# A change to a kernel

A Trainium2 kernel in raw Bass. Each change is traced through the code before it is run; then its result is given, and at the end why.

## The inputs

The reference program's inputs, by name, type and shape:

~~~text
x: float32 [4, 2048, 512]
ctx_768: float32 [4, 77, 384]
L0_xattn_W_text: float32 [512, 512]
L0_xattn_b_text: float32 [512]
L0_xattn_W_audio: float32 [384, 512]
L0_xattn_b_audio: float32 [512]
L0_xattn_W_out: float32 [512, 512]
L0_xattn_b_out: float32 [512]
L0_xattn_g1: float32 [512]
L0_xattn_beta1: float32 [512]
L0_xattn_g2: float32 [512]
L0_xattn_beta2: float32 [512]
L0_xattn_g_out: float32 [512]
L0_xattn_beta_out: float32 [512]
~~~

## The kernel

This version passes the check below. Parts that the changes do not touch are left out, as marked.

~~~python
from contextlib import ExitStack
import concourse.bass as bass
from concourse import mybir
F32 = mybir.dt.float32
F32R = mybir.dt.float32r
ALU = mybir.AluOpType
ACT = mybir.ActivationFunctionType
AX_X = mybir.AxisListType.X
P = 128
EPS = 1e-5
def cross_attention(nc, x, ctx, w_text, b_text, w_audio, b_audio, w_out, b_out,
                    g1, beta1, g2, beta2, g_out, beta_out, out):
    B, L, D = x.shape
    _, S, DA = ctx.shape
    H = w_text.shape[1]
    KD, KA, KH = D // P, DA // P, H // P
    SCALE = float(H) ** -0.5
    assert D == H == 4 * P and DA % P == 0 and S < P
    T = 2
    ROWS = T * P
    STEPS = B * L // ROWS
    PER_BATCH = L // ROWS
    BS = B * S
    KEYS = [(at, min(P, BS - at)) for at in range(0, BS, P)]
    SW = S + 3
    LIN, NXBAR = S, S + 1
    YW = D - P
    WIDTH = [YW + SW] + [D - k * P + SW for k in range(1, KD)]
    OFFSET = [0, WIDTH[0] + P] + [WIDTH[0] + P + sum(WIDTH[1:k]) for k in range(2, KD)]
    DIAG0 = WIDTH[0]
    COLS = sum(WIDTH) + P
    SCORE_AT = [OFFSET[k] + WIDTH[k] - SW for k in range(KD)]
    with ExitStack() as stack:
        def sb(name, shape, dt=F32):
            return stack.enter_context(nc.sbuf_tensor(name, shape, dt))
        def sem(name):
            return stack.enter_context(nc.semaphore(name))
        psT = stack.enter_context(nc.psum_tensor("psT", [P, T, 512], F32))
        psA = stack.enter_context(nc.psum_tensor("psA", [P, T, 512], F32))
        psB = stack.enter_context(nc.psum_tensor("psB", [P, 512], F32))
        psE = stack.enter_context(nc.psum_tensor("psE", [P, 512], F32))
        psO = stack.enter_context(nc.psum_tensor("psO", [P, T, 512], F32))
        ident = sb("ident", [P, P])
        proj_hi = sb("proj_hi", [P, B, COLS], F32R)
        proj_lo = sb("proj_lo", [P, B, COLS], F32R)
        val_hi = sb("val_hi", [S, B, H], F32R)
        val_lo = sb("val_lo", [S, B, H], F32R)
        score_c = sb("score_c", [P, B, SW])
        score_d = sb("score_d", [P, B, S])
        gain = sb("gain", [P, H])
        shift = sb("shift", [P, H])
        neg_half = sb("neg_half", [P, 4])
        eps_sum = sb("eps_sum", [P, T])
        xs = sb("xs", [P, B, T, D])
        x_hi = sb("x_hi", [P, 2, T, D], F32R)
        x_lo = sb("x_lo", [P, 2, T, D], F32R)
# ... lines 57 to 67 left out
        prob_lo = sb("prob_lo", [S, 2, T * P], F32R)
        hid = sb("hid", [P, 2, T, H])
        sq_sum = sb("sq_sum", [P, B, T])
        var2 = sb("var2", [P, B, T])
        rstd2 = sb("rstd2", [P, B, T])
        shift2 = sb("shift2", [P, B, T])
# ... lines 74 to 134 stand in the diff
        proj_psum, sc_ready, quad_ready = sem("proj_psum"), sem("sc_ready"), sem("quad_ready")
        var_sum, var_ready, rstd_ready = sem("var_sum"), sem("var_ready"), sem("rstd_ready")
        logits_ready = sem("logits_ready")
        max_ready = sem("max_ready")
        prob_ready = sem("prob_ready")
        inv_ready, probT_psum = sem("inv_ready"), sem("probT_psum")
        prob_hi_ready, prob_lo_ready = sem("prob_hi_ready"), sem("prob_lo_ready")
        mix_psum, hid_ready, sq_ready = sem("mix_psum"), sem("hid_ready"), sem("sq_ready")
        var2_ready, rstd2_ready, shift2_ready = sem("var2_ready"), sem("rstd2_ready"), sem("shift2_ready")
# ... lines 144 to 150 stand in the diff
                    body(b, i, lambda lag: True)
            for b in range(B):
                body(b, STEPS // B, lambda lag, b=b: b - lag < 0)
        def wait_if_positive(eng, s, per, i, const):
            value = per * B * i + const
            if isinstance(i, int) and value <= 0:
                return
            eng.wait_ge(s, value)
# ... lines 159 to 173 stand in the diff
                        sp.dma_start(xs[:, b, t, :], src).then_inc(x_loaded[b][t], 16)
                if live(5):
                    q, j = (b - 5) % B, i + (b - 5) // B
                    wait_if_positive(sp, out_ready, T, i, T * (b - 5) + T)
                    dst = out[q, bass.ds(j * ROWS, ROWS), :].rearrange("(p t) d -> p t d", t=T)
                    sp.dma_start(dst, zs[:, q, :, :]).then_inc(out_stored[q], 16)
# ... lines 180 to 192 left out
        def _(pool):
# ... lines 194 to 202 left out
            for buf in (proj_hi, proj_lo):
                for k in range(KD):
                    at = SCORE_AT[k]
                    nc.gpsimd.memset(f32(buf[:, :, at + S:at + SW]), 0.0).then_inc(pool_own, 1)
            pool.wait_ge(pool_own, 3 + 2 * KD)
            for k in range(KD):
# ... lines 209 to 218 stand in the diff
            nc.gpsimd.tensor_scalar(gain[:], gain[:], float(H) ** 0.5, 0.0, ALU.mult, ALU.add).then_inc(gain_ready, 1)
            pool.wait_ge(gain_ready, 1)
            def body(b, i, live):
# ... lines 222 to 238 left out
                if live(4):
                    q = (b - 4) % B
                    for t in range(T):
                        wait_if_positive(pool, zg_ready, T, i, T * (b - 4) + t + 1)
                        nc.gpsimd.tensor_tensor(zs[:, q, t, :], zs[:, q, t, :], shift[:], ALU.add).then_inc(out_ready, 1)
# ... lines 244 to 304 stand in the diff
                nc.scalar.activation(x_hi[:, b % 2, t, :], psT[:, t, :], ACT.Copy).then_inc(x_hi_ready, 1)
            def square(b, i, t):
# ... lines 307 to 309 left out
                nc.scalar.activation(waste_act[:, t, :], hid[:, (b - 3) % 2, t, :], ACT.Square,
                                     bias=sc[:, q, t, NXBAR:NXBAR + 1],
                                     accum_out=sq_sum[:, q, t:t + 1]).then_inc(sq_ready, 1)
            def body(b, i, live):
# ... lines 314 to 333 left out
                if live(3):
# ... lines 335 to 337 left out
                    if not isinstance(stored, int) or stored > 0:
                        act.wait_ge(out_stored[q], 16 * stored)
# ... lines 340 to 345 stand in the diff
            own = [0]
            def link(ins):
# ... lines 348 to 458 stand in the diff
                                        ALU.subtract).then_inc(x_lo_ready, 1)
            def quadratic(b, i, t, lag):
                q = (b - lag) % B
                wait_if_positive(dve, proj_psum, T, i, T * (b - lag) + t + 1)
                nc.vector.tensor_tensor(sc[:, q, t, :], psA[:, t, YW:YW + SW], score_c[:, q, :], ALU.add).then_inc(sc_ready, 1)
                wait_if_positive(dve, quad_ready, T, i, T * (b - lag - 1) + t + 1)
                nc.vector.tensor_tensor_reduce(out=waste_dve[:, 2 * t, 0:YW], in0=psA[:, t, 0:YW], in1=xs[:, q, t, P:D],
                                               scale=1.0, scalar=0.0, op0=ALU.mult, op1=ALU.add,
                                               accum_out=quad_a[:, q, t:t + 1])
                wait_if_positive(dve, sc_ready, T, i, T * (b - lag) + t + 1)
                nc.vector.tensor_tensor_reduce(out=waste_dve[:, 2 * t + 1, 0:P], in0=psB[:, 0:P], in1=xs[:, q, t, 0:P],
                                               scale=1.0, scalar=sc[:, q, t, LIN:LIN + 1], op0=ALU.mult, op1=ALU.add,
                                               accum_out=quad_b[:, q, t:t + 1]).then_inc(quad_ready, 1)
# ... lines 472 to 477 left out
            def body(b, i, live):
# ... lines 479 to 505 left out
                if live(2):
                    wait_if_positive(dve, prob_hi_ready, 1, i, b - 1)
                    nc.vector.tensor_tensor(prob_lo[:, b % 2, :], psE[0:S, 0:T * P], f32(prob_hi[:, b % 2, :]),
# ... lines 509 to 544 stand in the diff
            pe.wait_ge(beta1_loaded, 16)
# ... lines 546 to 608 stand in the diff
                for n in range(first, first + count):
                    part, w, k = PASSES[n]
                    skip = 0 if k == 0 else (k - 1) * P
                    nc.tensor.matmul(psA[:, t, skip:YW + SW], part[:, par, t, k * P:(k + 1) * P],
                                     w[:, q, OFFSET[k]:OFFSET[k] + WIDTH[k]], start=(n == 0), stop=(n == len(PASSES) - 1))
            def project_diagonal(b, i, t):
                q, par = (b - 1) % B, (b - 1) % 2
                wait_if_positive(pe, quad_ready, T, i, T * (b - 1) + t)
                for n in range(3):
                    part, w, _ = PASSES[n]
                    last = nc.tensor.matmul(psB[:, 0:P], part[:, par, t, 0:P], w[:, q, DIAG0:DIAG0 + P],
# ... lines 620 to 626 stand in the diff
                    project(b, i, 0, 0, len(PASSES))
                    project_diagonal(b, i, 0)
# ... lines 629 to 632 left out
                if live(2):
                    wait_if_positive(pe, prob_ready, T, i, T * (b - 2) + T)
                    wait_if_positive(pe, prob_lo_ready, 1, i, b - 2)
                    for t in range(T):
                        last = nc.tensor.transpose(psE[0:S, t * P:(t + 1) * P], prob[:, b % 2, t, :], ident[:])
                    last.then_inc(probT_psum, 1)
                if live(1):
                    project(b, i, 1, half, len(PASSES) - half)
                    project_diagonal(b, i, 1)
# ... lines 642 to 647 stand in the diff
                            last = nc.tensor.matmul(psO[:, t, :], pr[:, b % 2, t * P:(t + 1) * P], v[:, q, :],
                                                    start=(n == 0), stop=(n == 2))
# ... lines 650 to 670 left out
~~~

## The check

Each version is built for the chip and then run in the instruction-level simulator with its race detector on. The run must end, and the outputs must be finite and agree with the reference within bounds. A version can fail by a data race, a semaphore race, a deadlock, NaN or inf, wrong values, a read of memory that it has not written, or a refusal by the build. The simulator fills memory that was never written with NaN and refuses most reads of bytes that still belong to an earlier tile.

## Change 1, to the kernel above

~~~diff
--- before.py
+++ after.py
@@ -74,61 +74,76 @@
         zs = sb("zs", [P, B, T, H])
         waste_dve = sb("waste_dve", [P, 4, H], mybir.dt.bfloat16)
         waste_act = sb("waste_act", [P, 2, H], mybir.dt.bfloat16)
-        wt = sb("wt", [P, KD, H])
-        wa = sb("wa", [P, KA, H])
-        wo = sb("wo", [P, KH, H])
-        cx = sb("cx", [S, B, DA])
-        cxT = sb("cxT", [P, KA, BS])
-        wtT = sb("wtT", [P, KH, D])
-        wgT = sb("wgT", [P, KH, D])
         vec_rows = sb("vec_rows", [4 * KH, P])
         vec_cols = sb("vec_cols", [P, 4 * KH])
         g1s = sb("g1s", [P, KH])
         bt_rows = sb("bt_rows", [P, H])
         beta1_rows = sb("beta1_rows", [P, H])
         bo_rows = sb("bo_rows", [P, H])
-        btT = sb("btT", [P, KH, P])
+        btT_hi = sb("btT_hi", [P, KH, P], F32R)
+        btT_lo = sb("btT_lo", [P, KH, P], F32R)
         beta1T = sb("beta1T", [P, KH, P])
         sums = sb("sums", [P, 16])
+        osums = sb("osums", [P, KH + 1])
         lin = sb("lin", [P, KD])
+        wa = sb("wa", [P, KA, H])
+        cxT = sb("cxT", [P, KA, BS])
         vT = sb("vT", [P, KH, BS])
-        osums = sb("osums", [P, KH + 1])
+        vT_hi = sb("vT_hi", [P, KH, BS], F32R)
+        vT_lo = sb("vT_lo", [P, KH, BS], F32R)
+        kg_hi = sb("kg_hi", [P, KH, BS], F32R)
+        kg_lo = sb("kg_lo", [P, KH, BS], F32R)
+        wo_hi = sb("wo_hi", [P, KH, H], F32R)
+        wo_lo = sb("wo_lo", [P, KH, H], F32R)
+        kvar = sb("kvar", [P, 4])
+        krstd = sb("krstd", [P, 4])
         room = [zs[:].rearrange("p b t h -> p (b t h)"), hid[:].rearrange("p c t h -> p (c t h)")]
         used = [0, 0]
         def borrow(where, n):
             used[where] += n
             assert used[where] <= room[where].shape[1]
             return room[where][:, used[where] - n:used[where]]
-        vbuf = borrow(0, B * H).rearrange("p (b h) -> p b h", b=B)[0:S]
+        values = borrow(0, B * H)
+        vbuf = values.rearrange("p (b h) -> p b h", b=B)[0:S]
+        cx = values[:, 0:B * DA].rearrange("p (b d) -> p b d", b=B)[0:S]
         kSq = borrow(0, KH * BS).rearrange("p (k n) -> p k n", k=KH)
         kSqSum = borrow(0, BS)
         kT = borrow(1, KH * BS).rearrange("p (k n) -> p k n", k=KH)
         mean_of = borrow(1, P)
         ones = borrow(1, P)
         diag = borrow(1, BS)
-        kvar = sb("kvar", [P, 4])
-        krstd = sb("krstd", [P, 4])
-        wt_loaded, wa_loaded, wo_loaded = sem("wt_loaded"), sem("wa_loaded"), sem("wo_loaded")
+        wt = xs[:, 0:2].rearrange("p b t d -> p (b t) d")
+        wo = xs[:, 2:4].rearrange("p b t d -> p (b t) d")
+        wtT_hi = x_hi[:].rearrange("p c t d -> p (c t) d")
+        wtT_lo = x_lo[:].rearrange("p c t d -> p (c t) d")
+        wt_loaded = [sem(f"wt_loaded{n}") for n in range(2)]
+        wa_loaded, wo_loaded = sem("wa_loaded"), sem("wo_loaded")
         ctx_loaded, vec_loaded = sem("ctx_loaded"), sem("vec_loaded")
         bt_loaded, beta1_loaded, bo_loaded = sem("bt_loaded"), sem("beta1_loaded"), sem("bo_loaded")
-        gs_loaded = sem("gs_loaded")
-        ident_ready, ones_ready = sem("ident_ready"), sem("ones_ready")
+        gs_loaded, t_copied = sem("gs_loaded"), sem("t_copied")
+        ident_ready, ones_ready, gain_ready = sem("ident_ready"), sem("ones_ready"), sem("gain_ready")
         cxT_psum, cxT_ready = sem("cxT_psum"), sem("cxT_ready")
         vec_psum, vec_ready = sem("vec_psum"), sem("vec_ready")
         g1s_ready = sem("g1s_ready")
-        vT_psum, vT_ready = sem("vT_psum"), sem("vT_ready")
-        wc_ready, wtT_psum, wtT_ready, wgT_ready = sem("wc_ready"), sem("wtT_psum"), sem("wtT_ready"), sem("wgT_ready")
-        bc_ready, rowsT_psum, rowsT_ready = sem("bc_ready"), sem("rowsT_psum"), sem("rowsT_ready")
+        vT_psum, vT_ready, vT_hi_ready, vT_lo_ready = sem("vT_psum"), sem("vT_ready"), sem("vT_hi_ready"), sem("vT_lo_ready")
+        wsum_act, wc_ready, wtT_psum = sem("wsum_act"), sem("wc_ready"), sem("wtT_psum")
+        wtT_hi_ready, wtT_lo_ready, lin_ready = sem("wtT_hi_ready"), sem("wtT_lo_ready"), sem("lin_ready")
+        bc_ready, rowsT_psum, rowsT_ready, btT_hi_ready = sem("bc_ready"), sem("rowsT_psum"), sem("rowsT_ready"), sem("btT_hi_ready")
         g_psum, g_hi, g_lo = sem("g_psum"), sem("g_hi"), sem("g_lo")
         mean_psum, kc_ready, ksq_ready, kvar_psum = sem("mean_psum"), sem("kc_ready"), sem("ksq_ready"), sem("kvar_psum")
+        ksqsum_ready, diag_ready, krows_psum = sem("ksqsum_ready"), sem("diag_ready"), sem("krows_psum")
         kvar_ready, krstd_ready, kn_ready, kT_ready = sem("kvar_ready"), sem("krstd_ready"), sem("kn_ready"), sem("kT_ready")
-        gain_ready, ksqsum_ready = sem("gain_ready"), sem("ksqsum_ready")
-        diag_ready, krows_psum = sem("diag_ready"), sem("krows_psum")
-        osums_ready, wo_ready, bo_ready = sem("osums_ready"), sem("wo_ready"), sem("bo_ready")
+        kg_hi_ready, kg_lo_ready = sem("kg_hi_ready"), sem("kg_lo_ready")
+        osums_ready, wo_hi_ready, wo_ready, bo_ready = sem("osums_ready"), sem("wo_hi_ready"), sem("wo_ready"), sem("bo_ready")
         val_psum, val_ready, val_hi_ready, val_lo_ready = sem("val_psum"), sem("val_ready"), sem("val_hi_ready"), sem("val_lo_ready")
         m_psum, m_hi, m_lo, cd_psum, cd_ready = sem("m_psum"), sem("m_hi"), sem("m_lo"), sem("cd_psum"), sem("cd_ready")
-        proj_ready0, extras_ready = sem("proj_ready0"), sem("extras_ready")
+        extras_ready, lin_hi_ready, lin_lo_ready = sem("extras_ready"), sem("lin_hi_ready"), sem("lin_lo_ready")
         dve_own, pool_own, act_own = sem("dve_own"), sem("pool_own"), sem("act_own")
+        W_BANK = (psT[:, 0], psT[:, 1], psO[:, 0], psO[:, 1])
+        V_BANK = (psA[:, 0], psA[:, 1], psB[:], psE[:])
+        VAL_BANK = (psB[:], psE[:], psB[:], psA[:, 1])
+        M_BANK = (psO[:, 0], psO[:, 1], psE[:], psB[:])
+        T_PARTS = [(0, DIAG0, P), (0, 0, YW)] + [(k, OFFSET[k], D - k * P) for k in range(1, KD)]
         x_loaded = [[sem(f"x_loaded{b}{t}") for t in range(T)] for b in range(B)]
         out_stored = [sem(f"out_stored{b}") for b in range(B)]
         xT_psum, x_hi_ready, x_lo_ready = sem("xT_psum"), sem("x_hi_ready"), sem("x_lo_ready")
@@ -144,7 +159,7 @@
         z_ready, zg_ready, out_ready = sem("z_ready"), sem("zg_ready"), sem("out_ready")
         f32 = lambda ap: ap.bitcast(F32)
         def pipeline(eng, body):
-            for b in range(B):
+            for b in range(1, B):
                 body(b, 0, lambda lag, b=b: b - lag >= 0)
             with eng.Fori(1, STEPS // B) as i:
                 for b in range(B):
@@ -159,15 +174,25 @@
         block = stack.enter_context(nc.Block())
         @block.sync
         def _(sp):
-            sp.dma_start(wt[:], w_text.rearrange("(k p) h -> p k h", p=P)).then_inc(wt_loaded, 16)
+            sp.dma_start(cx, ctx.rearrange("b s d -> s b d")).then_inc(ctx_loaded, 16)
+            wt_rows = w_text.rearrange("(k p) h -> p k h", p=P)
+            for n in range(2):
+                sp.dma_start(wt[:, 2 * n:2 * n + 2, :], wt_rows[:, 2 * n:2 * n + 2, :]).then_inc(wt_loaded[n], 16)
             sp.dma_start(wa[:], w_audio.rearrange("(k p) h -> p k h", p=P)).then_inc(wa_loaded, 16)
-            sp.dma_start(wo[:], w_out.rearrange("(k p) h -> p k h", p=P)).then_inc(wo_loaded, 16)
-            for n, row in enumerate((bo_rows,)):
-                sp.dma_start(row[:], b_out.rearrange("(a h) -> a h", a=1).to_broadcast([P, H])).then_inc(bo_loaded, 16)
-            sp.dma_start(gain[:], g_out.rearrange("(a h) -> a h", a=1).to_broadcast([P, H])).then_inc(gs_loaded, 16)
-            sp.dma_start(shift[:], beta_out.rearrange("(a h) -> a h", a=1).to_broadcast([P, H])).then_inc(gs_loaded, 16)
+            sp.dma_start(wo, w_out.rearrange("(k p) h -> p k h", p=P)).then_inc(wo_loaded, 16)
             def body(b, i, live):
                 if live(0):
+                    if isinstance(i, int) and i == 0:
+                        if b == 0:
+                            sp.wait_ge(wtT_psum, KH)
+                            sp.wait_ge(lin_ready, KD)
+                        if b == 2:
+                            for part, (k, at, n) in enumerate(T_PARTS):
+                                for buf, made in ((proj_hi, g_hi), (proj_lo, g_lo)):
+                                    sp.wait_ge(made, part + 1)
+                                    one = f32(buf[:, 0:1, at:at + n])
+                                    sp.dma_start(f32(buf[:, 1:B, at:at + n]), one.to_broadcast([P, B - 1, n])).then_inc(t_copied, 16)
+                            sp.wait_ge(wo_ready, KH)
                     for t in range(T):
                         wait_if_positive(sp, hid_ready, T, i, T * (b - B) + t + 1)
                         src = x[b, bass.ds(i * ROWS, ROWS), :].rearrange("(p t) d -> p t d", t=T)[:, t, :]
@@ -209,10 +234,10 @@
                 at = SCORE_AT[k] + NXBAR
                 nc.gpsimd.memset(f32(proj_hi[:, :, at:at + 1]), -1.0 / D).then_inc(extras_ready, 1)
             pool.wait_ge(osums_ready, 1)
-            nc.gpsimd.tensor_scalar(bo_rows[:], bo_rows[:], osums[:, KH:KH + 1], 0.0, ALU.add, ALU.add).then_inc(bo_ready, 1)
-            pool.wait_ge(pool_own, 3 + 2 * KD)
-            for k in range(KH):
-                nc.gpsimd.tensor_scalar(wo[:, k, :], wo[:, k, :], osums[:, k:k + 1], 0.0, ALU.add, ALU.add).then_inc(wo_ready, 1)
+            nc.gpsimd.tensor_scalar(bo_rows[:], bo_rows[:], 1.0, osums[:, KH:KH + 1], ALU.mult, ALU.add).then_inc(bo_ready, 1)
+            for k in range(KH):
+                pool.wait_ge(vT_hi_ready, k + 1)
+                nc.gpsimd.tensor_tensor(vT_lo[:, k, :], vT[:, k, :], f32(vT_hi[:, k, :]), ALU.subtract).then_inc(vT_lo_ready, 1)
             pool.wait_ge(kvar_ready, 1)
             nc.gpsimd.tensor_tensor(krstd[:, 0:3], kvar[:, 0:3], neg_half[:, 0:3], ALU.pow).then_inc(krstd_ready, 1)
             pool.wait_ge(gs_loaded, 32)
@@ -244,61 +269,80 @@
             pipeline(pool, body)
         @block.scalar
         def _(act):
-            act.dma_start(cx[:], ctx.rearrange("b s d -> s b d")).then_inc(ctx_loaded, 16)
             for n, v in enumerate((g1, g2, beta2, b_audio)):
                 act.dma_start(vec_rows[n * KH:(n + 1) * KH, :], v.rearrange("(k p) -> k p", p=P)).then_inc(vec_loaded, 16)
-            act.dma_start(bt_rows[:], b_text.rearrange("(a h) -> a h", a=1).to_broadcast([P, H])).then_inc(bt_loaded, 16)
-            act.dma_start(beta1_rows[:], beta1.rearrange("(a h) -> a h", a=1).to_broadcast([P, H])).then_inc(beta1_loaded, 16)
+            def load_row(row, v, loaded):
+                act.dma_start(row[:], v.rearrange("(a h) -> a h", a=1).to_broadcast([P, H])).then_inc(loaded, 16)
+            load_row(bt_rows, b_text, bt_loaded)
+            act.wait_ge(ones_ready, 1)
+            nc.scalar.activation(waste_act[:, 0, 0:1], mean_of[:, 0:1], ACT.Exp).then_inc(act_own, 1)
             for k in range(KA):
                 act.wait_ge(cxT_psum, k + 1)
-                nc.scalar.activation(cxT[:, k, :], (psA[:, 0], psA[:, 1], psB)[k][:, 0:BS], ACT.Copy).then_inc(cxT_ready, 1)
+                nc.scalar.activation(cxT[:, k, :], V_BANK[k][:, 0:BS], ACT.Copy).then_inc(cxT_ready, 1)
+            load_row(beta1_rows, beta1, beta1_loaded)
+            load_row(bo_rows, b_out, bo_loaded)
+            load_row(gain, g_out, gs_loaded)
+            load_row(shift, beta_out, gs_loaded)
+            for n, k in enumerate((1, 3)):
+                act.wait_ge(wt_loaded[n], 16)
+                act.wait_ge(act_own, n + 1)
+                nc.scalar.activation(waste_act[:, 0, :], wt[:, k, :], ACT.Copy, scale=-1.0 / H,
+                                     accum_out=sums[:, k:k + 1]).then_inc(act_own, 1)
+                wsum_done = n + 2
+            for k in range(KH):
+                act.wait_ge(wtT_psum, k + 1)
+                nc.scalar.activation(wtT_hi[:, k, :], W_BANK[k], ACT.Copy).then_inc(wtT_hi_ready, 1)
             act.wait_ge(vec_ready, 1)
             for k in range(KH):
                 act.wait_ge(vT_psum, k + 1)
-                nc.scalar.activation(vT[:, k, :], (psT[:, 0], psT[:, 1], psO[:, 0], psO[:, 1])[k][:, 0:BS], ACT.Identity,
+                nc.scalar.activation(vT[:, k, :], V_BANK[k][:, 0:BS], ACT.Identity,
                                      bias=vec_cols[:, 3 * KH + k:3 * KH + k + 1]).then_inc(vT_ready, 1)
             act.wait_ge(wo_loaded, 16)
             act.wait_ge(bo_loaded, 16)
             for k in range(KH + 1):
                 row = wo[:, k, :] if k < KH else bo_rows[:]
-                if k >= 2:
-                    act.wait_ge(act_own, k - 1)
+                act.wait_ge(act_own, wsum_done + max(k - 1, 0))
                 last = nc.scalar.activation(waste_act[:, k % 2, :], row, ACT.Copy, scale=-1.0 / H, accum_out=osums[:, k:k + 1])
                 last.then_inc(act_own if k < KH else osums_ready, 1)
-            act.wait_ge(g1s_ready, 1)
-            for k in range(KH):
-                act.wait_ge(wtT_ready, k + 1)
-                nc.scalar.activation(wgT[:, k, :], wtT[:, k, :], ACT.Copy, scale=g1s[:, k:k + 1]).then_inc(wgT_ready, 1)
+            def t_hi(parts):
+                for k, at, n in parts:
+                    act.wait_ge(g_psum, k + 1)
+                    if k == 0:
+                        skip = 0 if at == DIAG0 else P
+                        nc.scalar.activation(proj_hi[:, 0, at:at + n], W_BANK[k][:, skip:skip + n], ACT.Copy,
+                                             scale=(1.0 if at == DIAG0 else 2.0) / H).then_inc(g_hi, 1)
+                    else:
+                        last = nc.scalar.activation(proj_hi[:, 0, at:at + P], W_BANK[k][:, 0:P], ACT.Copy, scale=1.0 / H)
+                        if n > P:
+                            last = nc.scalar.activation(proj_hi[:, 0, at + P:at + n], W_BANK[k][:, P:n], ACT.Copy, scale=2.0 / H)
+                        last.then_inc(g_hi, 1)
+            t_hi(T_PARTS[0:2])
+            for k in range(KH):
+                act.wait_ge(kc_ready, k + 1)
+                nc.scalar.activation(kSq[:, k, :], kT[:, k, :], ACT.Square).then_inc(ksq_ready, 1)
+            t_hi(T_PARTS[2:])
             act.wait_ge(rowsT_psum, 1)
-            for k in range(KH):
-                nc.scalar.activation(btT[:, k, :], psB[:, k * P:(k + 1) * P], ACT.Copy, scale=g1s[:, k:k + 1])
+            nc.scalar.activation(btT_hi[:], psB[:], ACT.Copy).then_inc(btT_hi_ready, 1)
             act.wait_ge(rowsT_psum, 2)
             nc.scalar.activation(beta1T[:], psE[:], ACT.Copy, scale=SCALE).then_inc(rowsT_ready, 1)
-            for k in range(KH):
-                act.wait_ge(kc_ready, k + 1)
-                nc.scalar.activation(kSq[:, k, :], kT[:, k, :], ACT.Square).then_inc(ksq_ready, 1)
-            for k in range(KD):
-                act.wait_ge(g_psum, k + 1)
-                src = (psA[:, 0], psA[:, 1], psO[:, 0], psO[:, 1])[k]
-                at = DIAG0 if k == 0 else OFFSET[k]
-                last = nc.scalar.activation(proj_hi[:, 0, at:at + P], src[:, 0:P], ACT.Copy, scale=1.0 / H)
-                if k < KD - 1:
-                    n = D - (k + 1) * P
-                    at = 0 if k == 0 else OFFSET[k] + P
-                    last = nc.scalar.activation(proj_hi[:, 0, at:at + n], src[:, P:P + n], ACT.Copy, scale=2.0 / H)
-                last.then_inc(g_hi, 1)
-            for b in range(B):
+            def value_hi(b):
                 act.wait_ge(val_ready, b + 1)
                 nc.scalar.activation(val_hi[:, b, :], vbuf[:, b, :], ACT.Copy).then_inc(val_hi_ready, 1)
             for k in range(KH):
                 act.wait_ge(kn_ready, k + 1)
                 nc.scalar.activation(kT[:, k, :], kT[:, k, :], ACT.Identity,
                                      bias=vec_cols[:, 2 * KH + k:2 * KH + k + 1]).then_inc(kT_ready, 1)
+                if k >= 1:
+                    act.wait_ge(kT_ready, k)
+                    nc.scalar.activation(kg_hi[:, k - 1, :], kT[:, k - 1, :], ACT.Copy, scale=g1s[:, k - 1:k]).then_inc(kg_hi_ready, 1)
+            act.wait_ge(kT_ready, KH)
+            nc.scalar.activation(kg_hi[:, KH - 1, :], kT[:, KH - 1, :], ACT.Copy, scale=g1s[:, KH - 1:KH]).then_inc(kg_hi_ready, 1)
+            for b in range(3):
+                value_hi(b)
             for k in range(KD):
                 act.wait_ge(m_psum, k + 1)
-                src = (psA[:, 0], psA[:, 1], psO[:, 0], psO[:, 1])[k]
                 nc.scalar.activation(proj_hi[:, :, SCORE_AT[k]:SCORE_AT[k] + S],
-                                     src[:, 0:BS].rearrange("p (b s) -> p b s", b=B), ACT.Copy).then_inc(m_hi, 1)
+                                     M_BANK[k][:, 0:BS].rearrange("p (b s) -> p b s", b=B), ACT.Copy).then_inc(m_hi, 1)
             def hi_part(b, i, t):
                 wait_if_positive(act, xT_psum, T, i, T * b + t + 1)
                 wait_if_positive(act, proj_psum, T, i, T * (b - 2) + t + 1)
@@ -340,6 +384,9 @@
                     for t in range(T):
                         nc.scalar.activation(zs[:, q, t, :], hid[:, (b - 3) % 2, t, :], ACT.Identity,
                                              bias=shift2[:, q, t:t + 1], scale=rstd2[:, q, t:t + 1]).then_inc(z_ready, 1)
+            for t in range(T):
+                hi_part(0, 0, t)
+            value_hi(3)
             pipeline(act, body)
         @block.vector
         def _(dve):
@@ -348,111 +395,124 @@
                 own[0] += 1
                 ins.then_inc(dve_own, 1)
                 dve.wait_ge(dve_own, own[0])
-            dve.wait_ge(wt_loaded, 16)
-            link(nc.vector.reduce_sum(sums[:, 0:KD], wt[:], axis=AX_X))
-            link(nc.vector.tensor_scalar(sums[:, 0:KD], sums[:, 0:KD], -1.0 / H, None, ALU.mult))
-            for k in range(KD):
+            for n in range(2):
+                k = 2 * n
+                dve.wait_ge(wt_loaded[n], 16)
+                link(nc.vector.reduce_sum(sums[:, 8 + k:9 + k], wt[:, k, :], axis=AX_X))
+                link(nc.vector.tensor_scalar(sums[:, k:k + 1], sums[:, 8 + k:9 + k], -1.0 / H, None, ALU.mult))
                 nc.vector.tensor_scalar(wt[:, k, :], wt[:, k, :], sums[:, k:k + 1], None, ALU.add).then_inc(wc_ready, 1)
+                dve.wait_ge(act_own, n + 2)
+                nc.vector.tensor_scalar(wt[:, k + 1, :], wt[:, k + 1, :], sums[:, k + 1:k + 2], None, ALU.add).then_inc(wc_ready, 1)
             dve.wait_ge(vec_psum, 1)
             nc.vector.tensor_copy(vec_cols[:], psE[:, 0:4 * KH]).then_inc(vec_ready, 1)
             dve.wait_ge(vec_ready, 1)
             nc.vector.tensor_scalar(g1s[:], vec_cols[:, 0:KH], SCALE, None, ALU.mult).then_inc(g1s_ready, 1)
+            for k in range(KH):
+                dve.wait_ge(wtT_hi_ready, k + 1)
+                nc.vector.tensor_tensor(wtT_lo[:, k, :], W_BANK[k], f32(wtT_hi[:, k, :]), ALU.subtract).then_inc(wtT_lo_ready, 1)
             dve.wait_ge(bt_loaded, 16)
             link(nc.vector.reduce_sum(sums[:, 4:5], bt_rows[:], axis=AX_X))
-            link(nc.vector.tensor_scalar(sums[:, 4:5], sums[:, 4:5], -1.0 / H, None, ALU.mult))
-            nc.vector.tensor_scalar(bt_rows[:], bt_rows[:], sums[:, 4:5], None, ALU.add).then_inc(bc_ready, 1)
-            for k in range(KH):
-                dve.wait_ge(wtT_psum, k + 1)
-                src = (psA[:, 0], psA[:, 1], psO[:, 0], psO[:, 1])[k]
-                if k >= 2:
-                    dve.wait_ge(vT_ready, k + 1)
-                nc.vector.tensor_copy(wtT[:, k, :], src).then_inc(wtT_ready, 1)
+            link(nc.vector.tensor_scalar(sums[:, 5:6], sums[:, 4:5], -1.0 / H, None, ALU.mult))
+            nc.vector.tensor_scalar(bt_rows[:], bt_rows[:], sums[:, 5:6], None, ALU.add).then_inc(bc_ready, 1)
             dve.wait_ge(bc_ready, 1)
             dve.wait_ge(wc_ready, KD)
-            nc.vector.tensor_tensor_reduce(out=waste_dve[:, 3, :], in0=bt_rows[:], in1=bt_rows[:], scale=1.0 / H, scalar=EPS,
-                                           op0=ALU.mult, op1=ALU.add, accum_out=sums[:, 5:6]).then_inc(dve_own, 1)
             for k in range(KD):
-                if k == KD - 1:
-                    dve.wait_ge(dve_own, own[0] + 1)
-                nc.vector.tensor_tensor_reduce(out=waste_dve[:, (k + 3) % 3 if k < 3 else 3, :], in0=wt[:, k, :], in1=bt_rows[:],
-                                               scale=2.0 / H, scalar=0.0,
-                                               op0=ALU.mult, op1=ALU.add, accum_out=lin[:, k:k + 1]).then_inc(dve_own, 1)
-            own[0] += 1 + KD
-            dve.wait_ge(dve_own, own[0])
+                nc.vector.tensor_tensor_reduce(out=waste_dve[:, k, :], in0=wt[:, k, :], in1=bt_rows[:], scale=2.0 / H, scalar=0.0,
+                                               op0=ALU.mult, op1=ALU.add, accum_out=lin[:, k:k + 1]).then_inc(lin_ready, 1)
+            for k in range(KH):
+                dve.wait_ge(vT_ready, k + 1)
+                nc.vector.tensor_copy(vT_hi[:, k, :], vT[:, k, :]).then_inc(vT_hi_ready, 1)
+            dve.wait_ge(lin_ready, KD)
+            nc.vector.tensor_tensor_reduce(out=waste_dve[:, 0, :], in0=bt_rows[:], in1=bt_rows[:], scale=1.0 / H, scalar=EPS,
+                                           op0=ALU.mult, op1=ALU.add, accum_out=sums[:, 6:7]).then_inc(dve_own, 1)
+            own[0] += 1
             dve.wait_ge(extras_ready, 1 + KD)
-            for b in range(B):
-                nc.vector.tensor_copy(score_c[:, b, LIN:LIN + 1], sums[:, 5:6])
             for k in range(KD):
                 at = SCORE_AT[k] + LIN
-                for b in range(B):
-                    last = nc.vector.tensor_copy(proj_hi[:, b, at:at + 1], lin[:, k:k + 1])
-            link(last)
+                nc.vector.tensor_copy(proj_hi[:, :, at], lin[:, k:k + 1].to_broadcast([P, B])).then_inc(lin_hi_ready, 1)
+            dve.wait_ge(dve_own, own[0])
+            nc.vector.tensor_copy(score_c[:, :, LIN], sums[:, 6:7].to_broadcast([P, B]))
+            dve.wait_ge(lin_hi_ready, KD)
             for k in range(KD):
                 at = SCORE_AT[k] + LIN
-                for b in range(B):
-                    last = nc.vector.tensor_tensor(proj_lo[:, b, at:at + 1], lin[:, k:k + 1],
-                                                   f32(proj_hi[:, b, at:at + 1]), ALU.subtract)
+                nc.vector.tensor_tensor(proj_lo[:, :, at], lin[:, k:k + 1].to_broadcast([P, B]),
+                                        f32(proj_hi[:, :, at]), ALU.subtract).then_inc(lin_lo_ready, 1)
+            def t_lo(parts):
+                for part, (k, at, n) in parts:
+                    dve.wait_ge(g_hi, max(part + 1, 2))
+                    if k == 0:
+                        skip = 0 if at == DIAG0 else P
+                        nc.vector.scalar_tensor_tensor(proj_lo[:, 0, at:at + n], W_BANK[k][:, skip:skip + n],
+                                                       (1.0 if at == DIAG0 else 2.0) / H, f32(proj_hi[:, 0, at:at + n]),
+                                                       ALU.mult, ALU.subtract).then_inc(g_lo, 1)
+                    else:
+                        last = nc.vector.scalar_tensor_tensor(proj_lo[:, 0, at:at + P], W_BANK[k][:, 0:P], 1.0 / H,
+                                                              f32(proj_hi[:, 0, at:at + P]), ALU.mult, ALU.subtract)
+                        if n > P:
+                            last = nc.vector.scalar_tensor_tensor(proj_lo[:, 0, at + P:at + n], W_BANK[k][:, P:n], 2.0 / H,
+                                                                  f32(proj_hi[:, 0, at + P:at + n]), ALU.mult, ALU.subtract)
+                        last.then_inc(g_lo, 1)
+            t_lo(list(enumerate(T_PARTS))[0:2])
             dve.wait_ge(mean_psum, 1)
             for k in range(KH):
-                nc.vector.tensor_tensor(kT[:, k, :], vT[:, k, :], psT[:, 0, 0:BS], ALU.subtract).then_inc(kc_ready, 1)
+                nc.vector.tensor_tensor(kT[:, k, :], vT[:, k, :], psA[:, 0, 0:BS], ALU.subtract).then_inc(kc_ready, 1)
             for k in range(1, KH):
                 dve.wait_ge(ksq_ready, k + 1)
                 if k > 1:
                     dve.wait_ge(ksqsum_ready, k - 1)
                 nc.vector.tensor_tensor(kSqSum, kSq[:, 0, :] if k == 1 else kSqSum, kSq[:, k, :], ALU.add).then_inc(ksqsum_ready, 1)
-            for k in range(KD):
-                dve.wait_ge(g_hi, k + 1)
-                src = (psA[:, 0], psA[:, 1], psO[:, 0], psO[:, 1])[k]
-                at = DIAG0 if k == 0 else OFFSET[k]
-                last = nc.vector.scalar_tensor_tensor(proj_lo[:, 0, at:at + P], src[:, 0:P], 1.0 / H,
-                                                      f32(proj_hi[:, 0, at:at + P]), ALU.mult, ALU.subtract)
-                if k < KD - 1:
-                    n = D - (k + 1) * P
-                    at = 0 if k == 0 else OFFSET[k] + P
-                    last = nc.vector.scalar_tensor_tensor(proj_lo[:, 0, at:at + n], src[:, P:P + n], 2.0 / H,
-                                                          f32(proj_hi[:, 0, at:at + n]), ALU.mult, ALU.subtract)
-                last.then_inc(g_lo, 1)
-            dve.wait_ge(kvar_psum, 1)
             link(nc.vector.memset(kvar[:], 1.0))
-            for n, (at, w) in enumerate(KEYS):
-                last = nc.vector.tensor_scalar(kvar[0:w, n:n + 1], psT[0:w, 1, n:n + 1], EPS, None, ALU.add)
-            last.then_inc(kvar_ready, 1)
+            dve.wait_ge(osums_ready, 1)
+            for k in range(KH):
+                nc.vector.tensor_scalar(wo_hi[:, k, :], wo[:, k, :], osums[:, k:k + 1], None, ALU.add).then_inc(wo_hi_ready, 1)
+                if k == 1:
+                    dve.wait_ge(kvar_psum, 1)
+                    for n, (at, w) in enumerate(KEYS):
+                        last = nc.vector.tensor_scalar(kvar[0:w, n:n + 1], psA[0:w, 1, n:n + 1], EPS, None, ALU.add)
+                    last.then_inc(kvar_ready, 1)
+                if k >= 1:
+                    dve.wait_ge(wo_hi_ready, k)
+                    nc.vector.scalar_tensor_tensor(wo_lo[:, k - 1, :], wo[:, k - 1, :], osums[:, k - 1:k], f32(wo_hi[:, k - 1, :]),
+                                                   ALU.add, ALU.subtract).then_inc(wo_ready, 1)
+            dve.wait_ge(wo_hi_ready, KH)
+            nc.vector.scalar_tensor_tensor(wo_lo[:, KH - 1, :], wo[:, KH - 1, :], osums[:, KH - 1:KH], f32(wo_hi[:, KH - 1, :]),
+                                           ALU.add, ALU.subtract).then_inc(wo_ready, 1)
             dve.wait_ge(krstd_ready, 1)
             for n, (at, w) in enumerate(KEYS):
                 last = nc.vector.tensor_scalar(diag[0:w, at:at + w], ident[0:w, 0:w], krstd[0:w, n:n + 1], None, ALU.mult)
             last.then_inc(diag_ready, 1)
-            for b in range(B):
+            t_lo(list(enumerate(T_PARTS))[2:])
+            dve.wait_ge(btT_hi_ready, 1)
+            nc.vector.tensor_tensor(btT_lo[:], psB[:].rearrange("p (k m) -> p k m", k=KH), f32(btT_hi[:]), ALU.subtract).then_inc(rowsT_ready, 1)
+            dve.wait_ge(krows_psum, 1)
+            for k in range(KH):
+                nc.vector.scalar_tensor_tensor(kT[:, k, :], kT[:, k, :], vec_cols[:, KH + k:KH + k + 1], psA[:, 0, 0:BS],
+                                               ALU.mult, ALU.mult).then_inc(kn_ready, 1)
+            def value(b):
                 dve.wait_ge(val_psum, b + 1)
-                if b == 0:
-                    dve.wait_ge(bo_ready, 1)
-                src = (psB, psE)[b % 2]
-                nc.vector.tensor_tensor(vbuf[:, b, :], src[0:S, :], bo_rows[0:S, :], ALU.add).then_inc(val_ready, 1)
-                if b == 0:
-                    dve.wait_ge(krows_psum, 1)
-                    for k in range(KH):
-                        nc.vector.scalar_tensor_tensor(kT[:, k, :], kT[:, k, :], vec_cols[:, KH + k:KH + k + 1], psT[:, 0, 0:BS],
-                                                       ALU.mult, ALU.mult).then_inc(kn_ready, 1)
-            dve.wait_ge(g_hi, KD)
-            dve.wait_ge(g_lo, KD)
-            for buf in (proj_hi, proj_lo):
-                for at, n in [(0, YW), (DIAG0, P)] + [(OFFSET[k], D - k * P) for k in range(1, KD)]:
-                    for b in range(1, B):
-                        last = nc.vector.tensor_copy(buf[:, b, at:at + n], f32(buf[:, 0, at:at + n]))
-            for b in range(B):
+                nc.vector.tensor_tensor(vbuf[:, b, :], VAL_BANK[b][0:S, :], bo_rows[0:S, :], ALU.add).then_inc(val_ready, 1)
+            def value_lo(b):
                 dve.wait_ge(val_hi_ready, b + 1)
                 nc.vector.tensor_tensor(val_lo[:, b, :], vbuf[:, b, :], f32(val_hi[:, b, :]), ALU.subtract).then_inc(val_lo_ready, 1)
+            dve.wait_ge(bo_ready, 1)
+            value(0)
+            for k in range(KH):
+                dve.wait_ge(kg_hi_ready, k + 1)
+                nc.vector.scalar_tensor_tensor(kg_lo[:, k, :], kT[:, k, :], g1s[:, k:k + 1], f32(kg_hi[:, k, :]),
+                                               ALU.mult, ALU.subtract).then_inc(kg_lo_ready, 1)
+            value(1)
+            value(2)
             dve.wait_ge(cd_psum, 1)
-            nc.vector.tensor_copy(score_c[:, :, 0:S], psT[:, 0, 0:BS].rearrange("p (b s) -> p b s", b=B))
+            nc.vector.tensor_copy(score_d[:], psA[:, 1, 0:BS].rearrange("p (b s) -> p b s", b=B)).then_inc(cd_ready, 1)
             dve.wait_ge(cd_psum, 2)
-            nc.vector.tensor_copy(score_d[:], psT[:, 1, 0:BS].rearrange("p (b s) -> p b s", b=B)).then_inc(cd_ready, 1)
+            nc.vector.tensor_copy(score_c[:, :, 0:S], psA[:, 0, 0:BS].rearrange("p (b s) -> p b s", b=B)).then_inc(cd_ready, 1)
+            for b in range(3):
+                value_lo(b)
             for k in range(KD):
                 dve.wait_ge(m_hi, k + 1)
-                src = (psA[:, 0], psA[:, 1], psO[:, 0], psO[:, 1])[k]
                 dst = slice(SCORE_AT[k], SCORE_AT[k] + S)
-                nc.vector.tensor_tensor(proj_lo[:, :, dst], src[:, 0:BS].rearrange("p (b s) -> p b s", b=B),
+                nc.vector.tensor_tensor(proj_lo[:, :, dst], M_BANK[k][:, 0:BS].rearrange("p (b s) -> p b s", b=B),
                                         f32(proj_hi[:, :, dst]), ALU.subtract).then_inc(m_lo, 1)
-            dve.wait_ge(m_lo, KD)
-            dve.wait_ge(cd_ready, 1)
             def lo_part(b, i, t):
                 wait_if_positive(dve, x_hi_ready, T, i, T * b + t + 1)
                 nc.vector.tensor_tensor(x_lo[:, b % 2, t, :], psT[:, t, :], f32(x_hi[:, b % 2, t, :]),
@@ -509,36 +569,59 @@
                                             ALU.subtract).then_inc(prob_lo_ready, 1)
                 if live(0):
                     lo_part(b, i, 1)
+            lo_part(0, 0, 0)
+            value(3)
+            lo_part(0, 0, 1)
+            value_lo(3)
+            dve.wait_ge(cd_ready, 2)
             pipeline(dve, body)
         @block.tensor
         def _(pe):
+            def parts3(a_hi, a_lo, b_hi, b_lo):
+                return (a_hi, b_hi), (a_hi, b_lo), (a_lo, b_hi)
             pe.wait_ge(ident_ready, 1)
             pe.wait_ge(ctx_loaded, 16)
             for k in range(KA):
                 for b in range(B):
-                    last = nc.tensor.transpose((psA[:, 0], psA[:, 1], psB)[k][:, b * S:(b + 1) * S],
-                                               cx[:, b, k * P:(k + 1) * P], ident[0:S, 0:S])
+                    last = nc.tensor.transpose(V_BANK[k][:, b * S:(b + 1) * S], cx[:, b, k * P:(k + 1) * P], ident[0:S, 0:S])
                 last.then_inc(cxT_psum, 1)
+            for j in range(KD):
+                pe.wait_ge(wc_ready, j + 1)
+                for k in range(KH):
+                    last = nc.tensor.transpose(W_BANK[k][:, j * P:(j + 1) * P], wt[:, j, k * P:(k + 1) * P], ident[:])
+                    if j == KD - 1:
+                        last.then_inc(wtT_psum, 1)
             pe.wait_ge(vec_loaded, 64)
             nc.tensor.transpose(psE[:, 0:4 * KH], vec_rows[:], ident[0:4 * KH, 0:4 * KH]).then_inc(vec_psum, 1)
             pe.wait_ge(wa_loaded, 16)
             pe.wait_ge(cxT_ready, KA)
             for k in range(KH):
-                dst = (psT[:, 0], psT[:, 1], psO[:, 0], psO[:, 1])[k]
+                if k == KH - 1:
+                    pe.wait_ge(vec_ready, 1)
                 for j in range(KA):
-                    last = nc.tensor.matmul(dst[:, 0:BS], wa[:, j, k * P:(k + 1) * P], cxT[:, j, :],
+                    last = nc.tensor.matmul(V_BANK[k][:, 0:BS], wa[:, j, k * P:(k + 1) * P], cxT[:, j, :],
                                             start=(j == 0), stop=(j == KA - 1))
                 last.then_inc(vT_psum, 1)
-            pe.wait_ge(wc_ready, KD)
-            for k in range(KH):
-                if k >= 2:
-                    pe.wait_ge(vT_ready, k + 1)
-                dst = (psA[:, 0], psA[:, 1], psO[:, 0], psO[:, 1])[k]
-                for j in range(KD):
-                    last = nc.tensor.transpose(dst[:, j * P:(j + 1) * P], wt[:, j, k * P:(k + 1) * P], ident[:])
-                last.then_inc(wtT_psum, 1)
+            def gram(k):
+                passes = [(h, a, w) for h in range(KH) for a, w in parts3(wtT_hi, wtT_lo, wtT_hi, wtT_lo)]
+                for n, (h, a, w) in enumerate(passes):
+                    last = nc.tensor.matmul(W_BANK[k][:, 0:D - k * P], a[:, h, k * P:(k + 1) * P], w[:, h, k * P:D],
+                                            start=(n == 0), stop=(n == len(passes) - 1))
+                last.then_inc(g_psum, 1)
+            pe.wait_ge(wtT_lo_ready, KH)
+            gram(0)
+            pe.wait_ge(ones_ready, 2)
+            pe.wait_ge(vT_ready, KH)
+            for k in range(KH):
+                last = nc.tensor.matmul(psA[:, 0, 0:BS], mean_of, vT[:, k, :], start=(k == 0), stop=(k == KH - 1))
+            last.then_inc(mean_psum, 1)
+            for k in range(1, KD):
+                gram(k)
+            pe.wait_ge(ksqsum_ready, KH - 1)
+            for n, (at, w) in enumerate(KEYS):
+                last = nc.tensor.matmul(psA[0:w, 1, n:n + 1], kSqSum[:, at:at + w], mean_of[:, 0:1], start=True, stop=True)
+            last.then_inc(kvar_psum, 1)
             pe.wait_ge(bc_ready, 1)
-            pe.wait_ge(vec_ready, 1)
             for k in range(KH):
                 last = nc.tensor.transpose(psB[:, k * P:(k + 1) * P], bt_rows[:, k * P:(k + 1) * P], ident[:])
             last.then_inc(rowsT_psum, 1)
@@ -546,63 +629,58 @@
             for k in range(KH):
                 last = nc.tensor.transpose(psE[:, k * P:(k + 1) * P], beta1_rows[:, k * P:(k + 1) * P], ident[:])
             last.then_inc(rowsT_psum, 1)
-            pe.wait_ge(ones_ready, 2)
-            pe.wait_ge(vT_ready, KH)
-            for k in range(KH):
-                last = nc.tensor.matmul(psT[:, 0, 0:BS], mean_of, vT[:, k, :], start=(k == 0), stop=(k == KH - 1))
-            last.then_inc(mean_psum, 1)
-            pe.wait_ge(wtT_ready, KH)
+            def values_product(b):
+                if b == 2:
+                    pe.wait_ge(val_ready, 1)
+                passes = [(h, a, w) for h in range(KH) for a, w in parts3(vT_hi, vT_lo, wo_hi, wo_lo)]
+                for n, (h, a, w) in enumerate(passes):
+                    last = nc.tensor.matmul(VAL_BANK[b][0:S, :], a[:, h, b * S:(b + 1) * S], w[:, h, :],
+                                            start=(n == 0), stop=(n == len(passes) - 1))
+                last.then_inc(val_psum, 1)
+            pe.wait_ge(diag_ready, 1)
+            for at, w in KEYS:
+                last = nc.tensor.matmul(psA[:, 0, at:at + w], ones[0:w, :], diag[0:w, at:at + w], start=True, stop=True)
+            last.then_inc(krows_psum, 1)
+            pe.wait_ge(wo_ready, KH)
+            pe.wait_ge(vT_lo_ready, KH)
+            pe.wait_ge(rowsT_ready, 2)
+            for b in range(3):
+                values_product(b)
+            pe.wait_ge(kT_ready, KH)
+            for h in range(KH):
+                last = nc.tensor.matmul(psA[:, 1, 0:BS], beta1T[:, h, :], kT[:, h, :], start=(h == 0), stop=(h == KH - 1))
+            last.then_inc(cd_psum, 1)
+            pe.wait_ge(kg_lo_ready, KH)
+            passes = [(h, a, w) for h in range(KH) for a, w in parts3(btT_hi, btT_lo, kg_hi, kg_lo)]
+            for n, (h, a, w) in enumerate(passes):
+                last = nc.tensor.matmul(psA[:, 0, 0:BS], a[:, h, :], w[:, h, :], start=(n == 0), stop=(n == len(passes) - 1))
+            last.then_inc(cd_psum, 1)
+            passes = [(h, a, w) for h in range(KH) for a, w in parts3(wtT_hi, wtT_lo, kg_hi, kg_lo)]
             for k in range(KD):
-                dst = (psA[:, 0], psA[:, 1], psO[:, 0], psO[:, 1])[k]
-                for h in range(KH):
-                    last = nc.tensor.matmul(dst[:, 0:D - k * P], wtT[:, h, k * P:(k + 1) * P], wtT[:, h, k * P:D],
-                                            start=(h == 0), stop=(h == KH - 1))
-                last.then_inc(g_psum, 1)
-                if k == 1:
-                    pe.wait_ge(ksqsum_ready, KH - 1)
-                    for n, (at, w) in enumerate(KEYS):
-                        last = nc.tensor.matmul(psT[0:w, 1, n:n + 1], kSqSum[:, at:at + w], mean_of[:, 0:1], start=True, stop=True)
-                    last.then_inc(kvar_psum, 1)
-            pe.wait_ge(wo_ready, KH)
-            pe.wait_ge(rowsT_ready, 1)
-            for b in range(B):
-                if b >= 2:
-                    pe.wait_ge(val_ready, b - 1)
-                dst = (psB, psE)[b % 2]
-                for h in range(KH):
-                    last = nc.tensor.matmul(dst[0:S, :], vT[:, h, b * S:(b + 1) * S], wo[:, h, :],
-                                            start=(h == 0), stop=(h == KH - 1))
-                last.then_inc(val_psum, 1)
-                if b == 0:
-                    pe.wait_ge(diag_ready, 1)
-                    for at, w in KEYS:
-                        last = nc.tensor.matmul(psT[:, 0, at:at + w], ones[0:w, :], diag[0:w, at:at + w], start=True, stop=True)
-                    last.then_inc(krows_psum, 1)
-            pe.wait_ge(kT_ready, KH)
-            for n, rows in enumerate((btT, beta1T)):
-                for h in range(KH):
-                    last = nc.tensor.matmul(psT[:, n, 0:BS], rows[:, h, :], kT[:, h, :], start=(h == 0), stop=(h == KH - 1))
-                last.then_inc(cd_psum, 1)
-            pe.wait_ge(wgT_ready, KH)
-            for k in range(KD):
-                pe.wait_ge(g_lo, k + 1)
-                dst = (psA[:, 0], psA[:, 1], psO[:, 0], psO[:, 1])[k]
-                for h in range(KH):
-                    last = nc.tensor.matmul(dst[:, 0:BS], wgT[:, h, k * P:(k + 1) * P], kT[:, h, :],
-                                            start=(h == 0), stop=(h == KH - 1))
+                pe.wait_ge(g_lo, len(T_PARTS))
+                pe.wait_ge(val_ready, 3)
+                for n, (h, a, w) in enumerate(passes):
+                    last = nc.tensor.matmul(M_BANK[k][:, 0:BS], a[:, h, k * P:(k + 1) * P], w[:, h, :],
+                                            start=(n == 0), stop=(n == len(passes) - 1))
                 last.then_inc(m_psum, 1)
-            pe.wait_ge(cd_ready, 1)
-            pe.wait_ge(m_lo, KD)
-            pe.wait_ge(val_lo_ready, B)
             def transpose_x(b, i, t):
                 pe.wait_ge(x_loaded[b][t], 16 * (i + 1))
                 wait_if_positive(pe, x_lo_ready, T, i, T * (b - 1) + t + 1)
                 for k in range(KD):
                     last = nc.tensor.transpose(psT[:, t, k * P:(k + 1) * P], xs[:, b, t, k * P:(k + 1) * P], ident[:])
                 last.then_inc(xT_psum, 1)
+            pe.wait_ge(g_lo, len(T_PARTS))
+            for t in range(T):
+                transpose_x(0, 0, t)
+            pe.wait_ge(cd_ready, 2)
+            values_product(3)
+            pe.wait_ge(m_lo, KD)
+            pe.wait_ge(lin_lo_ready, KD)
             PASSES = [(a, w, k) for k in range(KD) for a, w in ((x_hi, proj_hi), (x_hi, proj_lo), (x_lo, proj_hi))]
             def project(b, i, t, first, count):
                 q, par = (b - 1) % B, (b - 1) % 2
+                if isinstance(i, int) and (i, b, t, first) == (0, 2, 0, 0):
+                    pe.wait_ge(t_copied, 2 * 16 * len(T_PARTS))
                 if first == 0:
                     wait_if_positive(pe, x_lo_ready, T, i, T * (b - 1) + t + 1)
                     wait_if_positive(pe, quad_ready, T, i, T * (b - 2) + t + 1)
@@ -620,7 +698,7 @@
                                             start=(n == 0), stop=(n == 2))
                 last.then_inc(proj_psum, 1)
             def body(b, i, live):
-                half = len(PASSES) // 2
+                half = len(PASSES) // 3
                 if live(0):
                     transpose_x(b, i, 0)
                 if live(1):
@@ -642,6 +720,8 @@
                 if live(2):
                     q = (b - 2) % B
                     wait_if_positive(pe, prob_lo_ready, 1, i, b - 1)
+                    if isinstance(i, int) and (i, b) == (0, 2):
+                        pe.wait_ge(val_lo_ready, B)
                     for t in range(T):
                         wait_if_positive(pe, hid_ready, T, i, T * (b - 3) + t + 1)
                         for n, (pr, v) in enumerate(((prob_hi, val_hi), (prob_hi, val_lo), (prob_lo, val_hi))):
~~~

### Trace

1. The diff, hunk by hunk.
 - Allocations: `wt`/`wo` become views of `xs`, `wtT_hi/lo` of `x_hi/x_lo`, `cx` of `zs`; new `vT_*`, `kg_*`, `wo_*`, `btT_*`; bank tables; new semaphores.
 - `pipeline`: the first trip runs b=1..3.
 - SP: loads `cx`, halves of `wt`, `wa`, `wo`; gates before x loads; ten `t_copied` DMAs.
 - Pool: `bo_rows` as mult then add; `vT_lo`.
 - ACT: warm Exp, sums 1 and 3, `wtT_hi`, `t_hi`, `kg_hi`, `value_hi`, first `hi_part`.
 - DVE: sums 0 and 2, the lo halves, `wo_hi/lo`, values, first `lo_part`.
 - PE: three-pass setup products, early `transpose_x`, two late gates; `half` 6 to 4.

2. Is tile 0 still handled? PE calls `transpose_x(0, 0, t)`, ACT `hi_part(0, 0, t)`, DVE `lo_part(0, 0, t)`, each twice. For SP, the call of `body` is in left-out lines. SP has `live(5)` with B=4. The printed pipeline at i=1, b=0 with everything live would store tile −1, so SP cannot correctly use that helper; nothing printed shows tile 0 lost. Unseen lines decide the rest.

3. Do x loads overwrite live weights? `xs[:,0:2]` is `wt`. Readers: ACT sums (DVE waits `act_own` 2, 3), DVE sums and in-place adds, PE transposes, DVE `lin`. SP waits `wtT_psum` 4 and `lin_ready` 4 at b=0. `xs[:,2:4]` is `wo`, read by ACT osums, then `wo_hi`, then `wo_lo`; DVE waits `osums_ready`, and SP waits `wo_ready` 4 at b=2. Closed.

4. Counts on `act_own`: Exp gives 1, the two sums 2 and 3, so `wsum_done` is 3. Osums waits run 3, 3, 4, 5, 6; k=2 reuses waste slot 0 after k=0 brought 4. Closed. Exp reads `mean_of` after `ones_ready` 1; which memset comes first is in left-out lines.

5. W_BANK. PE transposes after `wc_ready` j+1, which DVE raises in order 0,1,2,3. ACT takes hi of k, DVE lo after `wtT_hi_ready` k+1, so the two never share bank k. `gram(0)` waits `wtT_lo_ready` 4. For bank 0, parts 0 and 1, DVE waits `max(part + 1, 2)` = 2, so ACT has left the bank; parts 2, 3, 4 have one bank each. Two instructions behind one increment sit on a FIFO engine. Closed.

6. V_BANK. cxT uses psA0, psA1, psB; vec uses psE; vT waits `cxT_ready` 3 and, for k=3, `vec_ready`. Mean in psA0 waits `vT_ready` 4. kvar in psA1 follows. krows in psA0 waits `diag_ready`, after the DVE reads of the mean. `btT_hi` reads psB on ACT, `btT_lo` on DVE after `btT_hi_ready`. `rowsT_ready` has two increments, one per engine, and PE waits for 2, the total. Values 0, 1, 2 use psB, psE, psB, the third after `val_ready` 1. cd uses psA1 then psA0, after `kT_ready` 4, which follows all krows reads. M waits `g_lo` 5 and `val_ready` 3, freeing psO, psE, psB.

7. Can value(3) in psA1 collide with `project` for t=1? `values_product(3)` waits `cd_ready` 2. DVE reads it in `value(3)`, then issues `lo_part(0, 0, 1)`, raising `x_lo_ready` to 2. `project(1, 0, 1, ...)` with first 0 waits for exactly 2, and VectorE is strict FIFO. That placement closes it.

8. Overlay `wtT_hi` on `x_hi`: last readers are the M products. ACT writes `x_hi` after `xT_psum`, raised by transposes PE issues after M; the Trainium skill (TensorE page) states matmuls complete in program order. `x_lo` follows `x_hi_ready`. Closed.

9. Copies of T. Five parts, two buffers, 16 each: 160. PE waits `2 * 16 * 5` = 160 at (0, 2, 0, 0), the first use of q=1; b=1 uses q=0. Since 160 is the full total, in-flight DMAs sharing the semaphore cannot meet it early. Source columns come after `g_hi`/`g_lo` part+1, and score columns are disjoint. `val_lo_ready` 4 is waited at (0, 2), the first mix.

10. Deadlock? Order at the join: PE transposes x 0, then values 3, then waits `m_lo` 4. ACT: `m_hi`, `hi_part` twice, `value_hi(3)`. DVE: `m_lo`, `lo_part` 0, value 3, `lo_part` 1, `value_lo(3)`. PE does not need DVE's later items before value 3. Earlier: PE's value 2 needs value(0), before `kg_lo` on DVE; `kg_hi` on ACT needs only `kn_ready`. Pool's `vT_lo` needs `osums_ready` and `vT_hi_ready`, before `kvar_ready` matters; DVE's `krstd` wait comes after it raised both. No cycle.

11. Borrowed room. Three kvar columns mean BS at most 384; with S near 77, `hid` holds 1232+128+128+308=1796 of 2048, `zs` 2048+1232+308=3588 of 4096. `cx` has DA = 384 by the three-bank tuple: 1536 of 2048. `cx` is read by PE long before `value(0)` writes there. SBUF: removed 40960 B, added about 40192 B, so no growth.

12. Values. `kg` carries SCALE·g1 formerly in `wgT` and `btT`, so M and c match; d keeps SCALE in `beta1T`. The dropped lo·lo term is small. `score_c[:, :, LIN]` has no increment, but the later `link` on DVE covers it. The proj lo columns wait for `lin_hi_ready` 4.

13. Operand legality: `vT_hi[:, h, b*S:(b+1)*S]` is a stationary F32R of S columns, possibly odd; moving widths 512, BS and D−kP are even. The Trainium skill does not say whether an odd stationary F32R count is limited. The possibility of a refusal stays, without a printed line to support it.

14. Weighing: no certain fault stands. The riskiest new access is the reuse of psA1 by value(3) beside `project`, closed by `lo_part(0, 0, 1)` after `value(3)`, with the `xs` overlay closed by SP's waits. A pass is the forecast, with residual risk in the F32R shape and unseen Pool lines.

Verdict before the run: it passes the check (chance of passing: 77 in 100).

### Result

The version passed the check.

## Why change 1 passed

A near version failed with a data race:

~~~text
PsumBankConflict: PSUM bank conflict (core 0): DVE READ(psT) and the earlier Activation READ(psT) both use PSUM bank 0, partitions 0-31, and nothing orders them: the earlier instruction is Activation instruction #30 and engine DVE is only synchronized with Activation instructions through #29.
Prior Instruction I-491 : ACT Activation wait:S[g_psum]>=1 out=[dt.float32r@proj_hi_set:[[6400, 128], [1, 384]]] in=[dt.float32@psT_set+128:[[1024, 128], [1, 384]], 0, 0.00390625, 0] func=ActivationFunctionType.Copy  update:S[g_hi]++1
[cut]
~~~

From that version to this one:

~~~diff
--- before.py
+++ after.py
@@ -440,5 +440,5 @@
             def t_lo(parts):
                 for part, (k, at, n) in parts:
-                    dve.wait_ge(g_hi, part + 1)
+                    dve.wait_ge(g_hi, max(part + 1, 2))
                     if k == 0:
                         skip = 0 if at == DIAG0 else P
~~~

The change splits the k = 0 result into two entries of `T_PARTS`, `(0, DIAG0, P)` and `(0, 0, YW)`. Both lie in `W_BANK[0]`, which is `psT[:, 0]`. ACT reads columns 0 to 127, raises `g_hi` to 1, then reads columns 128 to 511 and raises it to 2. The old code put both reads behind one increment (`last.then_inc(g_hi, 1)`), so a wait for `k + 1` covered the whole bank.

The near version waited `part + 1`, which is 1 for part 0. DVE could then read the bank while ACT was in its second read. The message names that pair: the ACT read of `psT_set+128` with 384 columns, scale 0.00390625 = 2/512, against a DVE read of psT, with DVE synchronized only through Activation #29. The two reads touch different columns, yet the bank and partitions are the same.

The line `dve.wait_ge(g_hi, max(part + 1, 2))` holds DVE until both ACT reads are done. Parts 2, 3 and 4 have a bank each, so `part + 1` is enough there.

The rule comes from the message. The PSUM page of the Trainium skill agrees: two engines in one bank and quadrant collide, reads against reads included. The simulator pass does not settle a chip run.

The trace in hindsight. The forecast was right. Step 5 decided it: it evaluated `max(part + 1, 2)` as 2 and concluded that ACT had left bank 0, though step 14 ranked psA1 as riskier.

Step 10 is false twice. "`kg_hi` on ACT needs only `kn_ready`": the code also waits `kT_ready` at 1, 2, 3 and 4, which ACT raises itself. "DVE's `krstd` wait comes after it raised both": DVE raises `vT_hi_ready`, but ACT raises `osums_ready`, which DVE waits for before `wo_hi`. The absence of a cycle stands.

The pass settles step 13's doubt for the build. Steps 2 and 4 rested on left-out lines, and step 7 on an unseen call of `project` for t = 1. Step 11 guessed S near 77; the message's row of 6400 gives COLS 1600 with B = 4, so SW is 80 and S is 77.

To carry over. When one PSUM bank's evacuation is split into parts with an increment each, check that a second engine's first wait covers every read the first engine makes of that bank and quadrant in the evacuation, or that the reads it does not cover wait for the second engine's, even where the columns differ.
